# A change to a kernel

A Trainium2 kernel in raw Bass. Each change is traced through the code before it is run; then its result is given, and at the end why.

## The inputs

From the reference program:

~~~python
kernel_name = 'mk_decoder_postln_d1_seqx_r8_e1b203'
~~~

The reference program's inputs, by name, type and shape:

~~~text
x: float32 [1, 1024, 128]
ctx_1024: float32 [1, 6404, 128]
mask_SxS2_ik0: int32 [1024, 6404]
L0_attn_Wq: float32 [128, 128]
L0_attn_bq: float32 [128]
L0_attn_Wk: float32 [128, 8]
L0_attn_bk: float32 [8]
L0_attn_Wv: float32 [128, 8]
L0_attn_bv: float32 [8]
L0_attn_Wo: float32 [128, 128]
L0_attn_bo: float32 [128]
L0_xattn_Wq: float32 [128, 128]
L0_xattn_bq: float32 [128]
L0_xattn_Wk: float32 [128, 128]
L0_xattn_bk: float32 [128]
L0_xattn_Wv: float32 [128, 128]
L0_xattn_bv: float32 [128]
L0_xattn_Wo: float32 [128, 128]
L0_xattn_bo: float32 [128]
L0_ffn_router_w: float32 [8, 128]
L0_ffn_router_b: float32 [8]
L0_ffn_expert_w: float32 [8, 128, 128]
L0_ffn_expert_b: float32 [8, 128]
~~~

## The kernel

This version passes the check below. Parts that the changes do not touch are left out, as marked.

~~~python
from contextlib import ExitStack
from functools import partial
import concourse.bass as bass
from concourse import mybir
F32 = mybir.dt.float32
BF16 = mybir.dt.bfloat16
I32 = mybir.dt.int32
U8 = mybir.dt.uint8
ALU = mybir.AluOpType
ACT = mybir.ActivationFunctionType
AX = mybir.AxisListType
ds = bass.ds
P = 128
D = 128
Q = 1024
QT = Q // P
HEADS = 16
DH = D // HEADS
GH = 2
NG = HEADS // GH
KEYS = 6404
PAIR = 256
NP = -(-KEYS // PAIR)
# ... lines 24 to 27 left out
MIN_PAIRS = 3
SPLIT = 3
SROWS = SPLIT * SPLIT * DH
PEN = SROWS
MAXROW = SROWS + 1
KR = MAXROW + SPLIT
CH = GH * PAIR // P
NBANK = GH * QT * PAIR // 512
E = 8
# ... lines 37 to 39 left out
VW = DH + 1
def decoder_layer(nc, t, out):
    ctx = ExitStack()
    with ctx:
        def sb(name, shape, dt=F32):
            return ctx.enter_context(nc.sbuf_tensor(name, shape, dt))
# ... lines 46 to 52 left out
        xT = sb("xT", [P, Q])
        wq_s, wo_s = sb("wq_s", [P, D]), sb("wo_s", [P, D])
        wq_x, wk_x, wv_x, wo_x = (sb(n, [P, D]) for n in ("wq_x", "wk_x", "wv_x", "wo_x"))
        wk_s, wv_s = sb("wk_s", [P, DH]), sb("wv_s", [P, DH])
        bq_s, bq_x, bk_x = sb("bq_s", [P, 1]), sb("bq_x", [P, 1]), sb("bk_x", [P, 1])
        bk_s = sb("bk_s", [DH, 1])
        bv_s = sb("bv_s", [P, DH])
        bv_x = sb("bv_x", [P, D])
        bo = sb("bo", [P, D])
        ident = sb("ident", [P, P])
        penI = sb("penI", [P, P], BF16)
        ones = sb("ones", [P, P], BF16)
        zrow = sb("zrow", [P, 512], BF16)
        Qs = sb("Qs", [P, HEADS, Q], BF16)
        Kself = sb("Kself", [P, Q], BF16)
        Kx = sb("Kx", [P, 3, GH, KPAD], BF16)
        prob = sb("prob", [P, CH, Q])
        Vs = sb("Vs", [P, Q // P, VW])
        Vx = sb("Vx", [P, NB, HEADS, VW])
        vst = sb("vst", [P, 2, GH, VW])
        real = sb("real", [P, NB])
        ctxs = sb("ctxs", [P, PAIR])
        kf = sb("kf", [P, PAIR])
        kr = sb("kr", [P, PAIR])
        vf = sb("vf", [P, 2, D])
        kp = sb("kp", [P, SPLIT, PAIR], BF16)
        gint = sb("gint", [P, QT, PAIR], I32)
        grow = sb("grow", [P, QT, PAIR], BF16)
        gcol = sb("gcol", [P, QT, PAIR], BF16)
        mx = sb("mx", [P, 2, GH * QT])
        mxt = sb("mxt", [P, GH * QT])
        negm = sb("negm", [GH * QT, P])
        negr = sb("negr", [GH * QT, P])
        mxp = sb("mxp", [GH * QT, SPLIT, P], BF16)
        osb = sb("osb", [P, 512])
        rden = sb("rden", [P, 4, 2 * GH])
        attn = sb("attn", [P, QT, D])
        cnt = sb("cnt", [P, NB])
        lp = sb("lp", [P, 2 * NB], BF16)
        sm = sb("sm", [P, 2, NP])
        down = sb("down", [P, NP])
        steer = sb("steer", [1, 4], I32)
        sc1 = sb("sc1", [P, 8])
        penr = sb("penr", [NB, P], BF16)
        stat = sb("stat", [P, QT, 6])
        mv = sb("mv", [P, QT, 2])
        rstd = sb("rstd", [P, QT])
        eps = sb("eps", [P, 1])
        lg = sb("lg", [P, 6, QT, E])
        rsm = sb("rsm", [P, 4, QT])
# ... lines 103 to 113 stand in the diff
        maskI = [Kx[:, b, :, :].rearrange("p h k -> p (h k)").bitcast(I32) for b in range(2)]
        dead8 = Kx[:, 2, 0, 0:KPAD // 2].bitcast(U8)
        acc8 = Kx[:, 2, 0, KPAD // 2:KPAD].bitcast(U8)
        acc = Kx[:, 2, 1, :]
        we = Kx[:, 0, :, :].rearrange("p h k -> p (h k)")[:, 0:2 * E * D].bitcast(F32) \
            .rearrange("p (e o) -> p e o", e=E)
        qd = dram("qd", [SPLIT, D, Q], BF16)
        ksd = dram("ksd", [SPLIT * DH, Q], BF16)
        kd = dram("kd", [HEADS, SPLIT * DH, KPAD], BF16)
        tail = dram("tail", [1 + SPLIT, KPAD], BF16)
        ST = [ps(f"ST{n}", [P, Q]) for n in range(2)]
        SR_BANK = (0, 1, 2, 0, 1, 2, 0, 1)
        SR_BACK = (2, 2, 4, 3, 3, 3, 3, 3)
        SR = [ps(f"SR{n}", [P, 512]) for n in range(2)]
        O = ps("O", [P, 512])
# ... lines 129 to 144 stand in the diff
        block = ctx.enter_context(nc.Block())
        def kstack(a, g, rows, hh, start, size):
            if a == "s":
                return Kself[0:rows, ds(start, size)]
            return Kx[0:rows, g % 3, hh, ds(start, size)]
        def loop(eng, start, end):
            if isinstance(end, int):
                yield from range(start, end)
            else:
                with eng.Fori(start, end) as i:
                    yield i
        def at(eng, value):
            return value if isinstance(value, int) else eng.snap(value)
        def wait_count(eng, semaphore, value):
            eng.wait_ge(semaphore, value)
            eng.sem_inc(S("passed"), 1)
        def pe_attention(pe, a, n, n1, general):
            rows_r = SROWS if a == "s" else SROWS + 1
            def row_bank(g, U, i, j):
                pe.wait_ge(S(a + "_row_free"), U * NBANK + (j + 3 - SR_BACK[j]))
                hh = j // (NBANK // GH)
                for r in range(2):
                    qt = 2 * (j % (NBANK // GH)) + r
                    o = SR[SR_BANK[j]][:, r * PAIR:(r + 1) * PAIR]
                    mm = nc.tensor.matmul(o, Qs[0:rows_r, GH * g + hh, qt * P:(qt + 1) * P],
                                          kstack(a, g, rows_r, hh, i * PAIR, PAIR),
                                          start=True, stop=not general, skip_group_check=True)
                    if general:
                        mm = nc.tensor.matmul(o, penI[:, :], grow[:, qt, :], start=False, stop=True,
                                              skip_group_check=True)
                mm.then_inc(S(a + "_row_ready"), 1)
# ... lines 176 to 181 left out
            def column(g, T, i, c):
                b, hh = c // GH, c % GH
# ... lines 184 to 186 left out
                for half in range(2):
                    mm = nc.tensor.matmul(ST[c % 2][:, half * 512:(half + 1) * 512],
                                          kstack(a, g, KR, hh, i * PAIR + b * P, P),
                                          Qs[0:KR, GH * g + hh, half * 512:(half + 1) * 512],
                                          start=True, stop=not general, skip_group_check=True)
                    if general:
                        for qt in range(4 * half, 4 * half + 4):
                            mm = nc.tensor.matmul(ST[c % 2][:, qt * P:(qt + 1) * P],
# ... lines 195 to 197 left out
                mm.then_inc(S(a + "_col_ready"), 1)
                if general and c == CH - 1:
                    pe.drain().then_inc(S("gcol_free"), 1)
            def values(T, i, b, back=0):
                pe.wait_ge(S(a + "_exp"), T * CH + (GH * b + GH + 2 - CH * back))
                if a == "x":
                    pe.wait_ge(S("v_staged"), T * 2 + (b + 1 - 2 * back))
                for hh in range(GH):
                    for half in range(2):
                        r = 32 * (2 * hh + half)
                        v = Vs[:, 2 * i + b, :] if a == "s" else vst[:, b, hh, :]
                        mm = nc.tensor.matmul(O[r:r + VW, :], v,
                                              prob[:, GH * b + hh, half * 512:(half + 1) * 512],
                                              start=False, stop=False, skip_group_check=True)
                mm.then_inc(S(a + "_pv"), 1)
            def clear_o(g):
                if g:
                    pe.wait_ge(S(a + "_o_copied"), g)
                nc.tensor.matmul(O[:, :], zrow[:, 0:P], zrow[:, :], start=True, stop=False,
                                 skip_group_check=True)
            def max_turn(g):
                pe.wait_ge(S(a + "_mx"), n1 * (g + 1))
# ... lines 220 to 223 left out
                nc.tensor.transpose(M[0:GH * QT, 0:P], mx[:, g % 2, :], ident[:, :]) \
                    .then_inc(S(a + "_mx_turned"), 1)
            def o_turn(g):
                pe.wait_ge(S(a + "_o_copied"), g + 1)
                pe.wait_ge(S(a + "_mx_copied"), min(g + 2, NG))
                if g:
                    pe.wait_ge(S(a + "_normed"), g)
                for t_ in range(4):
                    mm = nc.tensor.transpose(M[:, t_ * P:(t_ + 1) * P], osb[:, t_ * P:(t_ + 1) * P],
# ... lines 233 to 238 stand in the diff
            row_begin(0)
            for j in range(NBANK):
                row_bank(0, 0, 0, j)
            row_end()
# ... lines 243 to 255 left out
            def step(g, T, i, rg, ri, first=False, last=False):
# ... lines 257 to 266 left out
                if first:
                    rows(1), before(), rows(2)
                    pe.wait_ge(S(f"{a}_max_in{g % 2}"), 16 * SPLIT * (g // 2 + 1))
# ... lines 270 to 300 left out
        def act_attention(act, a, n):
            def step(T):
                for c in range(CH):
                    act.wait_ge(S(a + "_col_ready"), T * CH + (c + 1))
                    if c % GH == 0:
                        act.wait_ge(S(a + "_pv"), T * 2 + (c // GH + 1))
                    nc.scalar.activation(prob[:, c, :], ST[c % 2][:, :], ACT.Exp).then_inc(S(a + "_exp"), 1)
            def copy_o(g):
# ... lines 309 to 311 left out
                nc.scalar.copy(osb[:, :], O[:, :]).then_inc(S(a + "_o_copied"), 1)
# ... lines 313 to 320 left out
        def dve_attention(dve, a, n, n1):
# ... lines 322 to 334 left out
            def split_max(g):
                def chain(ins):
                    parts[0] += 1
                    ins.then_inc(S(a + "_mx_chain"), 1)
                    dve.wait_ge(S(a + "_mx_chain"), parts[0])
                dve.wait_ge(S(a + "_mx_turned"), g + 1)
                if g:
                    dve.wait_ge(S(f"{a}_max_in{(g - 1) % 2}"), 16 * SPLIT * ((g - 1) // 2 + 1))
# ... lines 343 to 351 left out
            def normalise(g):
                dve.wait_ge(S(a + "_o_turned"), g + 1)
                o = M[:, :].rearrange("p (t h f r) -> p t h f r", t=4, h=GH, f=2)
                nc.vector.reciprocal(rden[:, :, :], M[:, :].rearrange("p (t s r) -> p t s r", t=4, s=4)
                                     [:, :, :, DH]).then_inc(S(a + "_rden"), 1)
                dve.wait_ge(S(a + "_rden"), g + 1)
                rd = rden[:, :, :].rearrange("p t (h f) -> p t h f", h=GH)
                for hh in range(GH):
                    for half in range(2):
                        h0 = (GH * g + hh) * DH
                        ins = nc.vector.tensor_tensor(
                            attn[:, 4 * half:4 * half + 4, h0:h0 + DH], o[:, :, hh, half, 0:DH],
                            rd[:, :, hh, half].unsqueeze(2).to_broadcast([P, 4, DH]), ALU.mult)
                ins.then_inc(S(a + "_normed"), 1)
            dve.sem_inc(S(a + "_row_free"), 2)
# ... lines 367 to 374 left out
            for g in range(NG):
                T0 = at(dve, n * g)
                done = at(dve, n1 * (g + 1))
                if g + 1 < NG:
                    row_later(g + 1, at(dve, T0 + n + 1), done + 1)
                if g:
                    normalise(g - 1)
                if g + 1 < NG:
                    for i in loop(dve, 1, n1):
                        row_later(g + 1, at(dve, T0 + n + 1 + i), done + 1 + i)
# ... lines 385 to 391 left out
        def sp_max_rows(sp, a, g):
            sp.wait_ge(S(a + "_mx_parts"), g + 1)
            for k in range(SPLIT):
                sp.dma_start(Qs[MAXROW + k:MAXROW + k + 1, GH * g:GH * (g + 1), :]
                             .rearrange("o h (t f) -> o (h t) f", f=P),
                             mxp[:, k, :]).then_inc(S(f"{a}_max_in{g % 2}"), 16)
        def split3(e, src, rest, parts, chain):
            chain(e.tensor_copy(parts[0], src))
            chain(e.tensor_tensor(rest, src, parts[0], ALU.subtract))
            chain(e.tensor_copy(parts[1], rest))
            chain(e.tensor_tensor(src, rest, parts[1], ALU.subtract))
            chain(e.tensor_copy(parts[2], src))
        def chainer(eng, name):
            n_ = [0]
            def chain(ins):
                n_[0] += 1
                ins.then_inc(S(name), 1)
                eng.wait_ge(S(name), n_[0])
            return chain
        @block.sync
        def _(sp):
# ... lines 413 to 428 stand in the diff
            load(bv_x[:, :], t["bv_x"].rearrange("(o f) -> o f", o=1).to_broadcast([P, D]), "in_w")
            load(wr[:, :], t["wr"], "in_w")
# ... lines 431 to 458 stand in the diff
            p0 = sp.snap(sp.value_load(steer[0:1, 0:1], min_val=0, max_val=NP - MIN_PAIRS))
# ... lines 460 to 476 stand in the diff
                with sp.Fori(0, n) as i:
                    p = sp.snap(nc.s_assert_within(p0 + i, 0, NP - 1))
                    for k in range(SPLIT):
                        sp.dma_start(Kx[k * SPLIT * DH:(k + 1) * SPLIT * DH, g % 3, :, ds(i * PAIR, PAIR)],
                                     kd[GH * g:GH * (g + 1), :, ds(i * PAIR, PAIR)].rearrange("h r k -> r h k")) \
                            .then_inc(S(f"kx_in{g % 3}"), 16)
                    sp.dma_start(Kx[PEN:KR, g % 3, :, ds(i * PAIR, PAIR)],
                                 tail[:, ds(p * PAIR, PAIR)].rearrange("r (o k) -> r o k", o=1)
                                 .to_broadcast([1 + SPLIT, GH, PAIR])) \
                        .then_inc(S(f"kx_in{g % 3}"), 16)
# ... lines 487 to 499 stand in the diff
            sp.wait_ge(S("stored"), 16 * QT)
        @block.gpsimd
        def _(pool):
            g_ = nc.gpsimd
            g_.memset(ident[:, :], 0.0).then_inc(S("cst0"), 1)
            g_.memset(penI[:, :], 0.0).then_inc(S("cst0"), 1)
            g_.memset(real[:, :], 1.0).then_inc(S("cst0"), 1)
            pool.wait_ge(S("cst0"), 3)
            g_.affine_select(out=ident[:, :], in_=ident[:, :], compare_op=ALU.not_equal, fill=1.0, base=0,
                             pattern=[[-1, P]], channel_multiplier=1).then_inc(S("cst"), 1)
            g_.affine_select(out=penI[:, :], in_=penI[:, :], compare_op=ALU.not_equal, fill=PENALTY, base=0,
                             pattern=[[-1, P]], channel_multiplier=1).then_inc(S("cst"), 1)
            g_.affine_select(out=real[:, :], in_=real[:, :], compare_op=ALU.is_ge, fill=0.0, base=-FRONT,
                             pattern=[[P, NB]], channel_multiplier=1).then_inc(S("cst"), 1)
# ... lines 514 to 527 stand in the diff
                pool.wait_ge(S(f"mask_in{q % 2}"), 16 * (q // 2 + 1))
                dst = acc8 if q == 0 else dead8
                for c in range(4):
                    w = slice(c * half, (c + 1) * half)
                    g_.tensor_scalar(dst[:, w], maskI[q % 2][:, w], 0.0, None, ALU.is_equal) \
                        .then_inc(S("mask_used"), 1)
                pool.wait_ge(S("mask_used"), 4 * (q + 1))
                if q:
                    g_.tensor_tensor(acc8.bitcast(I32), acc8.bitcast(I32), dead8.bitcast(I32), ALU.add) \
                        .then_inc(S("mask_added"), 1)
                    pool.wait_ge(S("mask_added"), q)
                if q + 2 < QT:
                    load_mask(q + 2)
            g_.tensor_copy(acc[:, :], acc8).then_inc(S("mask_counts"), 1)
            pool.wait_ge(S("steered"), 1)
# ... lines 543 to 558 stand in the diff
                               .rearrange("p o h d -> p (o h) d")).then_inc(S("v_staged"), 1)
            def gen_fetch(dst, view, U, i):
                wait_count(pool, S(view + "_free"), U + 1)
                pool.dma_start(gint[:, :, :], t["mask"].rearrange("(t p) k -> p t k", p=P)
                               [:, :, ds(i * PAIR, PAIR)]).then_inc(S(view + "_in"), 16)
                wait_count(pool, S(view + "_in"), U * 16 + 16)
                g_.tensor_scalar(dst[:, :, :], gint[:, :, :], 0.0, None, ALU.is_equal) \
                    .then_inc(S(view + "_ready"), 1)
                wait_count(pool, S(view + "_ready"), U + 1)
            def stream(gen):
                if gen:
                    pool.sem_inc(S("grow_free"), 1)
                    pool.sem_inc(S("gcol_free"), 1)
                    with pool.Fori(0, n) as i:
                        gen_fetch(grow, "grow", i, i)
                    gen_fetch(grow, "grow", n, 0)
                def step(g, T, i, gr, ir):
                    if gen:
                        gen_fetch(gcol, "gcol", T, i)
                        if gr < NG:
                            gen_fetch(grow, "grow", pool.snap(T + n + 1), ir)
                    stage_v(g, T, i, 0)
                    stage_v(g, T, i, 1)
                for g in range(NG):
                    T0 = at(pool, n * g)
                    with pool.Fori(0, n1) as i:
                        step(g, pool.snap(T0 + i), i, g + 1, i + 1)
                    step(g, pool.snap(T0 + n1), n1, g + 2, 0)
            wait_count(pool, S("vx_made"), n * 4)
            with pool.If(general == 1):
                stream(True)
# ... lines 590 to 598 stand in the diff
        @block.vector
        def _(dve):
# ... lines 601 to 611 stand in the diff
                    n_[0] += 1
# ... lines 613 to 637 stand in the diff
                                    ALU.subtract, ALU.mult).then_inc(S(a + "_x"), 1)
                dve.wait_ge(S(a + "_xT"), 1)
                v.tensor_copy(xT[:, :], ST[0][:, :]).then_inc(S(a + "_xT_copied"), 1)
            dve.wait_ge(S("counted"), 1)
            ch(v.tensor_copy(cnt[:, :], M[:, 0:NB]))
            ch(v.tensor_scalar(lp[:, 0:NB], cnt[:, :], float(Q), None, ALU.is_lt))
            v.scalar_tensor_tensor(out=lp[:, NB:2 * NB], in0=cnt[:, :], scalar=0.0, in1=lp[:, 0:NB],
                                   op0=ALU.is_gt, op1=ALU.mult).then_inc(S("flags"), 1)
            dve.wait_ge(S("flag_sums"), 1)
# ... lines 647 to 653 stand in the diff
            ch(v.tensor_scalar(sc1[:, 4:5], sc1[:, 1:2], 0.0, None, ALU.is_gt))
            ch(v.tensor_tensor(sc1[:, 5:6], sc1[:, 3:4], sc1[:, 4:5], ALU.max))
            ch(v.tensor_scalar(sc1[:, 6:7], sc1[:, 5:6], float(NP), None, ALU.mult))
            ch(v.tensor_tensor(sc1[:, 6:7], sc1[:, 6:7], sc1[:, 2:3], ALU.max))
            ch(v.tensor_scalar(sc1[:, 6:7], sc1[:, 6:7], float(MIN_PAIRS), None, ALU.max))
            ch(v.tensor_scalar(sc1[:, 7:8], sc1[:, 6:7], -1.0, float(NP), ALU.mult, ALU.add))
            ch(v.tensor_copy(steer[0:1, 0:1], sc1[0:1, 7:8]))
            ch(v.tensor_copy(steer[0:1, 1:2], sc1[0:1, 6:7]))
            ch(v.tensor_scalar(steer[0:1, 3:4], sc1[0:1, 6:7], -1.0, None, ALU.add))
            v.tensor_copy(steer[0:1, 2:3], sc1[0:1, 5:6]).then_inc(S("steered"), 1)
            ch(v.tensor_scalar(sc1[:, 0:1], sc1[:, 5:6], -PENALTY, PENALTY, ALU.mult, ALU.add))
            v.tensor_scalar(penr[:, :], M[0:NB, 192:192 + P], float(Q), sc1[0:NB, 0:1], ALU.is_equal,
                            ALU.mult).then_inc(S("pen_made"), 1)
            dve.wait_ge(S("pen_made"), 1)
            n = dve.snap(dve.value_load(steer[0:1, 1:2], min_val=MIN_PAIRS, max_val=NP))
            n1 = dve.snap(dve.value_load(steer[0:1, 3:4], min_val=MIN_PAIRS - 1, max_val=NP - 1))
# ... lines 670 to 676 stand in the diff
                    blk = dve.snap(nc.s_assert_within((p0 + i) * 2 + b, 0, NB - 1))
                    dst = Vx[:, ds(i * 2 + b, 1), :, :].rearrange("p o h d -> p (o h) d")
                    v.tensor_tensor(vf[:, b, :], ST[1][:, b * D:(b + 1) * D], bv_x[:, :], ALU.add) \
                        .then_inc(S("vf_made"), 1)
                    dve.wait_ge(S("vf_made"), i * 2 + (b + 1))
                    v.tensor_scalar(dst[:, :, 0:DH], vf[:, b, :].rearrange("p (h d) -> p h d", d=DH),
# ... lines 683 to 691 stand in the diff
            L = M[:, 0:QT * E].rearrange("p (t e) -> p t e", e=E)
            def bc(a):
                return a.unsqueeze(2).to_broadcast([P, QT, E])
            ch(v.tensor_tensor(lg[:, 0], L, br[:, :].unsqueeze(1).to_broadcast([P, QT, E]), ALU.add))
            ch(v.tensor_reduce(rsm[:, 0, :], lg[:, 0], AX.X, ALU.max))
            ch(v.tensor_tensor(lg[:, 1], lg[:, 0], bc(rsm[:, 0, :]), ALU.subtract))
            v.tensor_tensor(lg[:, 3], lg[:, 0], bc(rsm[:, 0, :]), ALU.is_equal).then_inc(S("shifted"), 1)
            dve.wait_ge(S("shifted"), 1)
            ch(v.tensor_tensor(lg[:, 3], lg[:, 3], down[:, NP - E:NP].unsqueeze(1).to_broadcast([P, QT, E]), ALU.mult))
            ch(v.tensor_reduce(rsm[:, 1, :], lg[:, 3], AX.X, ALU.max))
            ch(v.tensor_tensor(lg[:, 4], lg[:, 3], bc(rsm[:, 1, :]), ALU.is_equal))
            dve.wait_ge(S("router_exp"), 1)
# ... lines 704 to 723 stand in the diff
                                ALU.subtract, ALU.mult).then_inc(S("out_done"), 1)
        @block.scalar
# ... lines 726 to 733 stand in the diff
            std("s")
            act.wait_ge(S("steered"), 1)
            n = act.snap(act.value_load(steer[0:1, 1:2], min_val=MIN_PAIRS, max_val=NP))
            act.preload_act_table(ACT.Exp)
            act.sem_inc(S("x_exp"), 2)
            act_attention(act, "x", n)
# ... lines 740 to 768 stand in the diff
            pe.sem_inc(S("s_pv"), 2)
            pe_attention(pe, "s", SELF_PAIRS, SELF_PAIRS - 1, False)
            pe.wait_ge(S("s_normed"), NG)
            pe.wait_ge(S("mask_counts"), 1)
            for j in range(NB):
                mm = mmul(M[:, j:j + 1], acc[:, j * P:(j + 1) * P], ones[:, 0:1], start=True, stop=True)
            mm.then_inc(S("counted"), 1)
            pe.wait_ge(S("flags"), 1)
            mmul(M[:, 64:64 + 2 * NB], ones[:, :], lp[:, :], start=True, stop=True)
            nc.tensor.transpose(M[0:NB, 192:192 + P], cnt[:, :], ident[:, :]).then_inc(S("flag_sums"), 1)
            pe.wait_ge(S("steered"), 1)
# ... lines 780 to 785 stand in the diff
                mmul(ST[0][:, 0:PAIR], wk_x[:, :], ctxs[:, :], start=True, stop=True).then_inc(S("x_k_ready"), 1)
                for b in range(2):
                    mm = mmul(ST[1][:, b * D:(b + 1) * D], ctxs[:, b * P:(b + 1) * P], wv_x[:, :],
                              start=True, stop=True)
                mm.then_inc(S("x_v_ready"), 1)
            def project_out(a, w):
# ... lines 792 to 794 left out
                for q in range(QT):
                    mm = nc.tensor.transpose(ST[0][:, q * P:(q + 1) * P], attn[:, q, :], ident[:, :])
                mm.then_inc(S(a + "_aT"), 1)
                pe.wait_ge(S(a + "_aT_copied"), 1)
                for q in range(QT):
                    mm = mmul(ST[1][:, q * D:(q + 1) * D], aT[:, q * P:(q + 1) * P], w[:, :], start=True, stop=True)
                    if q % 4 == 3:
                        mm.then_inc(S(a + "_y"), 1)
                pe.wait_ge(S(a + "_x"), QT)
                for q in range(QT):
                    mm = nc.tensor.transpose(ST[0][:, q * P:(q + 1) * P], x[:, q, :], ident[:, :])
                mm.then_inc(S(a + "_xT"), 1)
# ... lines 807 to 813 stand in the diff
                pe_attention(pe, "x", n, n1, True)
            with pe.Else():
                pe_attention(pe, "x", n, n1, False)
            project_out("x", wo_x)
# ... lines 818 to 837 stand in the diff
    from concourse.bass_utils import run_bass_kernel_spmd
    a = {k: np.asarray(v) for k, v in inputs.items()}
    x, c = a["x"][0], a["ctx_1024"][0]
    front = lambda m: np.concatenate([np.zeros((m.shape[0], FRONT), m.dtype), m], 1)
    laid = {
        "x": x, "xT": x.T, "ctxT": front(c.T), "mask": front(a["mask_SxS2_ik0"]),
        "wq_s": a["L0_attn_Wq"], "wk_s": a["L0_attn_Wk"], "wv_s": a["L0_attn_Wv"], "wo_s": a["L0_attn_Wo"],
        "bq_s": a["L0_attn_bq"], "bk_s": a["L0_attn_bk"], "bv_s": a["L0_attn_bv"], "bo_s": a["L0_attn_bo"],
        "wq_x": a["L0_xattn_Wq"].T, "wk_x": a["L0_xattn_Wk"].T, "wv_x": a["L0_xattn_Wv"].T,
        "wo_x": a["L0_xattn_Wo"].T,
        "bq_x": a["L0_xattn_bq"], "bk_x": a["L0_xattn_bk"], "bv_x": a["L0_xattn_bv"], "bo_x": a["L0_xattn_bo"],
        "wr": a["L0_ffn_router_w"].T, "br": a["L0_ffn_router_b"],
        "we": a["L0_ffn_expert_w"].transpose(2, 0, 1).reshape(D, E * D), "be": a["L0_ffn_expert_b"],
        "countdown": np.arange(NP, 0, -1).astype(np.float32),
# ... lines 852 to 858 left out
    out = nc.dram_tensor("out_0", (Q, D), F32, kind="ExternalOutput").ap()
    decoder_layer(nc, t, out)
    r = run_bass_kernel_spmd(nc, [arrays], core_ids=[0])
    return r.results[0]["out_0"].reshape(1, Q, D)
~~~

## The check

Each version is built for the chip and then run in the instruction-level simulator with its race detector on. The run must end, and the outputs must be finite and agree with the reference within bounds. A version can fail by a data race, a semaphore race, a deadlock, NaN or inf, wrong values, a read of memory that it has not written, or a refusal by the build. The simulator fills memory that was never written with NaN and refuses most reads of bytes that still belong to an earlier tile. The race detector takes semaphore waits and drains, with what follows from them, as order. Queue order serves between TensorE's matmuls and transposes, except in the row-tile case below; on another engine it does not order a compute instruction's write after an earlier compute instruction's read, whatever the distance. It also counts as data races, when nothing orders them, two engines on one PSUM bank and 32-partition quadrant, reads included; two matmuls from different row tiles of one tiling mode into one bank and quadrant; and two Pool instructions in which different Q7 cores both read or both write the same 16 partitions, the cores being counted from each operand's start partition. A wait on an engine's compute instruction covers its earlier compute instructions. Most reads of SBUF or PSUM bytes last written under another tensor's name are refused, padding included.

## Change 1, to the kernel above

~~~diff
--- before.py
+++ after.py
@@ -103,11 +103,10 @@
         wr = sb("wr", [P, E])
         br = sb("br", [P, E])
         be = sb("be", [E, D])
-        coefT = sb("coefT", [E, P])
         qf, qr = prob[:, 0, :], prob[:, 1, :]
         qp = prob[:, 2:4, :].bitcast(BF16)[:, :, :].rearrange("p a q -> p (a q)")[:, 0:SPLIT * Q] \
             .rearrange("p (a q) -> p a q", a=SPLIT)
-        aT = prob[:, 0, :]
+        aT, coefT = prob[:, 0, :], prob[0:E, 1, :]
         kp8 = [m_[0:DH, h * 4:h * 4 + 4, :].rearrange("p a b -> p (a b)") for m_, h in ((grow, 0), (grow, 1), (gcol, 0))]
         kf8 = gint[0:DH, 0:4, :].rearrange("p a b -> p (a b)").bitcast(F32)
         kr8 = gint[0:DH, 4:8, :].rearrange("p a b -> p (a b)").bitcast(F32)
@@ -129,16 +128,16 @@
         M = ps("M", [P, 512])
         SR.append(M)
         sems = {n_: sem(n_) for n_ in (
-            "in_x in_w cst0 cst q_out k_out k_in krow s_k_ready s_k_ev s_k_parts s_v_ready vs_ones vs_made "
+            "in_x in_r bo_added in_w cst0 cst q_out k_out k_in krow s_k_ready s_k_ev s_k_parts s_v_ready vs_ones vs_made "
             "mask_in0 mask_in1 mask_used mask_added mask_counts counted flags flag_sums steered pen_made "
             "ctx_in x_k_ready x_k_ev x_k_parts kd_out x_v_ready vf_made vx_made kx_in0 kx_in1 kx_in2 "
             "v_staged grow_in grow_ready grow_free gcol_in gcol_ready gcol_free dve_chain "
-            "passed bo2 logits shifted router_exp coef coefT coefT_copied y_all y_bias f_res f_var f_std "
+            "passed we_in logits shifted router_exp coef coefT coefT_copied y_all y_bias f_sum f_res f_stats f_var f_std "
             "out_done stored").split()}
         for a_ in "sx":
-            for n_ in ("q_ready q_parts q_in row_ready row_free mx mx_turned mx_copied mx_chain mx_parts "
+            for n_ in ("q_ready q_parts q_in0 q_in row_ready row_free mx mx_turned mx_copied mx_chain mx_parts "
                        "max_in0 max_in1 col_ready exp pv o_copied o_turned rden normed aT aT_copied y res "
-                       "var std x xT xT_copied").split():
+                       "stats var std x xT xT_copied").split():
                 sems[f"{a_}_{n_}"] = sem(f"{a_}_{n_}")
         def S(name):
             return sems[name]
@@ -233,6 +232,8 @@
                                              ident[:, :])
                 mm.then_inc(S(a + "_o_turned"), 1)
             def loaded(g):
+                if g == 1:
+                    pe.wait_ge(S(a + "_q_in"), 16 * 9)
                 if a == "x":
                     pe.wait_ge(S(f"kx_in{g % 3}"), n * (4 * 16 * (g // 3 + 1)))
             loaded(0)
@@ -413,16 +414,36 @@
             def load(dst, src, name):
                 sp.dma_start(dst, src).then_inc(S(name), 16)
             load(xT[:, :], t["xT"], "in_x")
-            load(wq_s[:, :], t["wq_s"], "in_x")
-            load(wk_s[:, :], t["wk_s"], "in_x")
-            load(wv_s[:, :], t["wv_s"], "in_x")
-            load(bq_s[:, :], t["bq_s"].rearrange("(p o) -> p o", o=1), "in_x")
-            load(bk_s[:, :], t["bk_s"].rearrange("(p o) -> p o", o=1), "in_x")
-            load(bv_s[:, :], t["bv_s"].rearrange("(o f) -> o f", o=1).to_broadcast([P, DH]), "in_x")
-            load(x[:, :, :], t["x"].rearrange("(t p) d -> p t d", p=P), "in_w")
-            load(wo_s[:, :], t["wo_s"], "in_w")
-            load(bo[:, :], t["bo_s"].rearrange("(o f) -> o f", o=1).to_broadcast([P, D]), "in_w")
-            for n_, b_ in (("wq_x", wq_x), ("wk_x", wk_x), ("wv_x", wv_x), ("wo_x", wo_x)):
+            load(x[:, :, :], t["x"].rearrange("(t p) d -> p t d", p=P), "in_r")
+            load(bo[:, :], t["bo_s"].rearrange("(o f) -> o f", o=1).to_broadcast([P, D]), "in_r")
+            sp.wait_ge(S("cst"), 7)
+            load(Qs[PEN:PEN + 1, :, :].rearrange("o h q -> o (h q)"), ones[:, :], "krow")
+            for h in range(2):
+                load(Kself[PEN:PEN + 1, h * 512:(h + 1) * 512], zrow[0:1, :], "krow")
+            def stack_q(a, beside=None):
+                base = {"s": 0, "x": 1}[a]
+                for k in range(SPLIT):
+                    sp.wait_ge(S(a + "_q_parts"), 2 * k + 1)
+                    load(qd[k], qp[:, k, :], "q_out")
+                if beside:
+                    beside()
+                sp.wait_ge(S("q_out"), 48 * (base + 1))
+                for name, h0, h1 in (("_q_in0", 0, GH), ("_q_in", GH, HEADS)):
+                    for k in range(SPLIT):
+                        for b in range(SPLIT):
+                            r = (k * SPLIT + b) * DH
+                            load(Qs[r:r + DH, h0:h1, :],
+                                 qd[k].rearrange("(h d) q -> d h q", d=DH)[:, h0:h1, :], a + name)
+                    if name == "_q_in0" and a == "s":
+                        sp.wait_ge(S("k_out"), 48)
+                        for k in range(SPLIT):
+                            load(Kself[k * SPLIT * DH:(k + 1) * SPLIT * DH, :], ksd[:, :], "k_in")
+            def k_out():
+                sp.wait_ge(S("s_k_parts"), 5)
+                for b in range(SPLIT):
+                    load(ksd[b * DH:(b + 1) * DH, :], kp8[b], "k_out")
+            stack_q("s", k_out)
+            for n_, b_ in (("wo_s", wo_s), ("wq_x", wq_x), ("wk_x", wk_x), ("wv_x", wv_x), ("wo_x", wo_x)):
                 load(b_[:, :], t[n_], "in_w")
             load(bq_x[:, :], t["bq_x"].rearrange("(p o) -> p o", o=1), "in_w")
             load(bk_x[:, :], t["bk_x"].rearrange("(p o) -> p o", o=1), "in_w")
@@ -431,28 +452,10 @@
             load(br[:, :], t["br"].rearrange("(o f) -> o f", o=1).to_broadcast([P, E]), "in_w")
             load(be[:, :], t["be"], "in_w")
             load(down[:, :], t["countdown"].rearrange("(o f) -> o f", o=1).to_broadcast([P, NP]), "in_w")
-            sp.wait_ge(S("cst"), 8)
-            for h in range(2):
-                load(Kself[PEN:PEN + 1, h * 512:(h + 1) * 512], zrow[0:1, :], "krow")
             for k in range(SPLIT):
                 load(tail[1 + k, :].rearrange("(a b) -> a b", a=NB), ones[0:NB, :], "krow")
-            def stack_q(a):
-                base = {"s": 0, "x": 1}[a]
-                for k in range(SPLIT):
-                    sp.wait_ge(S(a + "_q_parts"), 2 * k + 1)
-                    load(qd[k], qp[:, k, :], "q_out")
-                sp.wait_ge(S("q_out"), 48 * (base + 1))
-                for k in range(SPLIT):
-                    for b in range(SPLIT):
-                        r = (k * SPLIT + b) * DH
-                        load(Qs[r:r + DH, :, :], qd[k].rearrange("(h d) q -> d h q", d=DH), a + "_q_in")
-            sp.wait_ge(S("s_k_parts"), 5)
-            for b in range(SPLIT):
-                load(ksd[b * DH:(b + 1) * DH, :], kp8[b], "k_out")
-            stack_q("s")
-            sp.wait_ge(S("k_out"), 48)
-            for k in range(SPLIT):
-                load(Kself[k * SPLIT * DH:(k + 1) * SPLIT * DH, :], ksd[:, :], "k_in")
+            sp.wait_ge(S("bo_added"), 1)
+            load(bo[:, :], t["bo_x"].rearrange("(o f) -> o f", o=1).to_broadcast([P, D]), "in_w")
             for g in range(NG):
                 sp_max_rows(sp, "s", g)
             sp.wait_ge(S("steered"), 1)
@@ -460,17 +463,21 @@
             n = sp.snap(sp.value_load(steer[0:1, 1:2], min_val=MIN_PAIRS, max_val=NP))
             sp.wait_ge(S("pen_made"), 1)
             load(tail[0, :].rearrange("(a b) -> a b", a=NB), penr[:, :], "krow")
-            with sp.Fori(0, n) as i:
-                p = sp.snap(nc.s_assert_within(p0 + i, 0, NP - 1))
-                wait_count(sp, S("x_v_ready"), i)
-                sp.dma_start(ctxs[:, :], t["ctxT"][:, ds(p * PAIR, PAIR)]).then_inc(S("ctx_in"), 16)
-                wait_count(sp, S("x_k_parts"), (i + 1) * 5)
+            n1 = sp.snap(sp.value_load(steer[0:1, 3:4], min_val=MIN_PAIRS - 1, max_val=NP - 1))
+            def k_parts_out(i):
+                wait_count(sp, S("x_k_parts"), i * 5 + 5)
                 for b in range(SPLIT):
                     sp.dma_start(kd[:, b * DH:(b + 1) * DH, ds(i * PAIR, PAIR)], kp[:, b, :]) \
                         .then_inc(S("kd_out"), 16)
-                wait_count(sp, S("kd_out"), (i + 1) * 48)
-            stack_q("x")
-            sp.wait_ge(S("krow"), 16 * (2 + SPLIT + 1))
+            sp.dma_start(ctxs[:, :], t["ctxT"][:, ds(p0 * PAIR, PAIR)]).then_inc(S("ctx_in"), 16)
+            with sp.Fori(0, n1) as i:
+                p = sp.snap(nc.s_assert_within(p0 + i + 1, 0, NP - 1))
+                wait_count(sp, S("x_v_ready"), i + 1)
+                sp.dma_start(ctxs[:, :], t["ctxT"][:, ds(p * PAIR, PAIR)]).then_inc(S("ctx_in"), 16)
+                k_parts_out(i)
+            k_parts_out(n1)
+            wait_count(sp, S("kd_out"), n * 48)
+            sp.wait_ge(S("krow"), 16 * (3 + SPLIT + 1))
             def load_k(g):
                 if g >= 3:
                     wait_count(sp, S("x_pv"), n * (2 * (g - 2)) + 2)
@@ -487,13 +494,13 @@
             sp.wait_ge(S("counted"), 1)
             for g in range(3):
                 load_k(g)
+            stack_q("x")
             for g in range(NG):
                 sp_max_rows(sp, "x", g)
                 if g >= 1 and g + 2 < NG:
                     load_k(g + 2)
             sp.wait_ge(S("x_normed"), NG)
-            load(bo[:, :], t["bo_x"].rearrange("(o f) -> o f", o=1).to_broadcast([P, D]), "bo2")
-            load(we, t["we"].rearrange("d (e o) -> d e o", e=E), "bo2")
+            load(we, t["we"].rearrange("d (e o) -> d e o", e=E), "we_in")
             for q in range(QT):
                 sp.wait_ge(S("out_done"), q + 1)
                 load(out.rearrange("(t p) d -> p t d", p=P)[:, q, :], attn[:, q, :], "stored")
@@ -514,14 +521,13 @@
             g_.memset(ones[:, :], 1.0).then_inc(S("cst"), 1)
             g_.memset(zrow[:, :], 0.0).then_inc(S("cst"), 1)
             g_.memset(eps[:, :], EPS).then_inc(S("cst"), 1)
-            pool.wait_ge(S("s_k_ev"), 1)
-            ch = chainer(pool, "s_k_parts")
-            split3(g_, kf8, kr8, [kp8[b] for b in range(SPLIT)], ch)
             half = KPAD // 4
             def load_mask(q):
                 if q >= 2:
                     pool.wait_ge(S("mask_used"), 4 * (q - 1))
                 pool.dma_start(maskI[q % 2], t["mask"][q * P:(q + 1) * P, :]).then_inc(S(f"mask_in{q % 2}"), 16)
+            pool.wait_ge(S("s_q_in"), 16 * 9)
+            pool.wait_ge(S("k_in"), 48)
             load_mask(0)
             load_mask(1)
             for q in range(QT):
@@ -543,16 +549,6 @@
             n = pool.snap(pool.value_load(steer[0:1, 1:2], min_val=MIN_PAIRS, max_val=NP))
             n1 = pool.snap(pool.value_load(steer[0:1, 3:4], min_val=MIN_PAIRS - 1, max_val=NP - 1))
             general = pool.snap(pool.value_load(steer[0:1, 2:3], min_val=0, max_val=1))
-            with pool.Fori(0, n) as i:
-                wait_count(pool, S("x_k_ev"), i + 1)
-                wait_count(pool, S("kd_out"), i * 48)
-                c5 = pool.snap(i * 5)
-                k = [0]
-                def ch(ins):
-                    k[0] += 1
-                    ins.then_inc(S("x_k_parts"), 1)
-                    wait_count(pool, S("x_k_parts"), c5 + k[0])
-                split3(g_, kf[:, :], kr[:, :], [kp[:, b, :] for b in range(SPLIT)], ch)
             def stage_v(g, T, i, b):
                 wait_count(pool, S("x_pv"), T * 2 + (b + 1))
                 g_.tensor_copy(vst[:, b, :, :], Vx[:, ds(i * 2 + b, 1), GH * g:GH * (g + 1), :]
@@ -590,9 +586,11 @@
             with pool.Else():
                 stream(False)
         def layer_norm(dve, a, chain):
+            dve.wait_ge(S(a + "_res"), QT)
             for q in range(QT):
-                dve.wait_ge(S(a + "_res"), q + 1)
-                chain(nc.vector.bn_stats(stat[:, q, :], x[:, q, :]))
+                nc.vector.bn_stats(stat[:, q, :], x[:, q, :]).then_inc(S(a + "_stats"), 1)
+            for q in range(QT):
+                dve.wait_ge(S(a + "_stats"), q + 1)
                 nc.vector.bn_aggr(mv[:, q, :], stat[:, q, :]).then_inc(S(a + "_var"), 1)
             dve.wait_ge(S(a + "_std"), 1)
             chain(nc.vector.reciprocal(rstd[:, :], rstd[:, :]))
@@ -601,11 +599,10 @@
             v = nc.vector
             ch = chainer(dve, "dve_chain")
             v.memset(Kself[64:96, :], 1.0).then_inc(S("cst"), 1)
-            v.memset(Qs[64:96, :, :], 1.0).then_inc(S("cst"), 1)
             v.memset(Vs[:, :, :], 1.0).then_inc(S("vs_ones"), 1)
             def scaled_q(a, bq):
                 dve.wait_ge(S(a + "_q_ready"), 1)
-                dve.wait_ge(S("in_x" if a == "s" else "in_w"), 16 * (7 if a == "s" else 14))
+                dve.wait_ge(S("in_x" if a == "s" else "in_w"), 16 * (7 if a == "s" else 13))
                 ch(v.tensor_scalar(qf, ST[0][:, :], bq[:, 0:1], SCALE, ALU.add, ALU.mult))
                 n_ = [0]
                 def c2(ins):
@@ -613,25 +610,30 @@
                     ins.then_inc(S(a + "_q_parts"), 1)
                     dve.wait_ge(S(a + "_q_parts"), n_[0])
                 split3(v, qf, qr, [qp[:, b, :] for b in range(SPLIT)], c2)
+            scaled_q("s", bq_s)
             dve.wait_ge(S("s_k_ready"), 1)
             v.tensor_scalar(kf8, ST[1][0:DH, :], bk_s[:, 0:1], None, ALU.add).then_inc(S("s_k_ev"), 1)
-            scaled_q("s", bq_s)
+            dve.wait_ge(S("s_k_ev"), 1)
+            split3(v, kf8, kr8, [kp8[b] for b in range(SPLIT)], chainer(dve, "s_k_parts"))
             dve.wait_ge(S("s_v_ready"), 1)
             dve.wait_ge(S("vs_ones"), 1)
             v.tensor_tensor(Vs[:, :, 0:DH], M[:, 0:QT * DH].rearrange("p (b d) -> p b d", d=DH),
                             bv_s[:, :].unsqueeze(1).to_broadcast([P, QT, DH]), ALU.add) \
                 .then_inc(S("vs_made"), 1)
+            dve.wait_ge(S("in_r"), 32)
+            add_bo = lambda: v.tensor_tensor(x[:, :, :], x[:, :, :], bo[:, :].unsqueeze(1)
+                                             .to_broadcast([P, QT, D]), ALU.add)
+            add_bo().then_inc(S("bo_added"), 1)
+            dve.wait_ge(S("bo_added"), 1)
             dve_attention(dve, "s", SELF_PAIRS, SELF_PAIRS - 1)
             def project_out(a):
                 dve.wait_ge(S(a + "_aT"), 1)
                 v.tensor_copy(aT, ST[0][:, :]).then_inc(S(a + "_aT_copied"), 1)
-                dve.wait_ge(S("in_w"), 16 * 14)
-                if a == "x":
-                    dve.wait_ge(S("bo2"), 32)
-                for q in range(QT):
-                    dve.wait_ge(S(a + "_y"), q // 4 + 1)
-                    ch(v.tensor_tensor(x[:, q, :], x[:, q, :], ST[1][:, q * D:(q + 1) * D], ALU.add))
-                    v.tensor_tensor(x[:, q, :], x[:, q, :], bo[:, :], ALU.add).then_inc(S(a + "_res"), 1)
+                for h in range(2):
+                    dve.wait_ge(S(a + "_y"), h + 1)
+                    w = slice(4 * h, 4 * h + 4)
+                    v.tensor_tensor(x[:, w, :], x[:, w, :], ST[1][:, h * 512:(h + 1) * 512]
+                                    .rearrange("p (t d) -> p t d", d=D), ALU.add).then_inc(S(a + "_res"), 4)
                 layer_norm(dve, a, ch)
                 for q in range(QT):
                     v.tensor_scalar(x[:, q, :], x[:, q, :], mv[:, q, 0:1], rstd[:, q:q + 1],
@@ -647,7 +649,7 @@
             ch(v.tensor_reduce(sm[:, 0, :], M[:, 64:64 + NB].rearrange("p (k b) -> p k b", b=2), AX.X, ALU.max))
             ch(v.tensor_reduce(sc1[:, 1:2], M[:, 64 + NB:64 + 2 * NB], AX.X, ALU.max))
             ch(v.tensor_scalar(sm[:, 0, :], sm[:, 0, :], 0.0, None, ALU.is_gt))
-            dve.wait_ge(S("in_w"), 16 * 14)
+            dve.wait_ge(S("in_w"), 16 * 13)
             ch(v.tensor_tensor(sm[:, 1, :], sm[:, 0, :], down[:, :], ALU.mult))
             ch(v.tensor_reduce(sc1[:, 2:3], sm[:, 1, :], AX.X, ALU.max))
             ch(v.tensor_scalar(sc1[:, 3:4], sc1[:, 2:3], 0.0, None, ALU.is_equal))
@@ -670,7 +672,6 @@
             p0 = dve.snap(dve.value_load(steer[0:1, 0:1], min_val=0, max_val=NP - MIN_PAIRS))
             with dve.Fori(0, n) as i:
                 dve.wait_ge(S("x_k_ready"), i + 1)
-                dve.wait_ge(S("x_k_parts"), i * 5)
                 v.tensor_scalar(kf[:, :], ST[0][:, 0:PAIR], bk_x[:, 0:1], None, ALU.add).then_inc(S("x_k_ev"), 1)
                 dve.wait_ge(S("x_v_ready"), i + 1)
                 for b in range(2):
@@ -683,9 +684,20 @@
                                     real[:, ds(blk, 1)], None, ALU.mult).then_inc(S("vx_made"), 1)
                     v.tensor_copy(dst[:, :, DH:DH + 1], real[:, ds(blk, 1)].unsqueeze(1)
                                   .to_broadcast([P, HEADS, 1])).then_inc(S("vx_made"), 1)
+                c5 = dve.snap(i * 5)
+                k_ = [0]
+                def part(ins):
+                    k_[0] += 1
+                    ins.then_inc(S("x_k_parts"), 1)
+                    wait_count(dve, S("x_k_parts"), c5 + k_[0])
+                wait_count(dve, S("x_k_ev"), i + 1)
+                wait_count(dve, S("kd_out"), i * 48)
+                split3(v, kf[:, :], kr[:, :], [kp[:, b, :] for b in range(SPLIT)], part)
                 dve.wait_ge(S("vx_made"), i * 4 + 4)
             project_out("s")
             scaled_q("x", bq_x)
+            dve.wait_ge(S("in_w"), 16 * 13)
+            ch(add_bo())
             dve_attention(dve, "x", n, n1)
             project_out("x")
             dve.wait_ge(S("logits"), 1)
@@ -704,20 +716,27 @@
             ch(v.tensor_reduce(rsm[:, 2, :], lg[:, 2], AX.X, ALU.add))
             ch(v.reciprocal(rsm[:, 3, :], rsm[:, 2, :]))
             v.tensor_tensor(lg[:, 5], lg[:, 4], bc(rsm[:, 3, :]), ALU.mult).then_inc(S("coef"), 1)
-            dve.wait_ge(S("coef"), 1)
-            for q in range(QT):
-                dve.wait_ge(S("coefT"), q + 1)
-                v.tensor_copy(coefT[:, :], M[0:E, 128:128 + P]).then_inc(S("coefT_copied"), 1)
-                dve.wait_ge(S("y_all"), q + 1)
-                dve.wait_ge(S("y_bias"), q + 1)
-                ch(v.tensor_tensor(x[:, q, :], x[:, q, :], M[:, 256:256 + D], ALU.add))
-                for e in range(E):
-                    ins = v.scalar_tensor_tensor(out=x[:, q, :], in0=ST[q % 2][:, e * D:(e + 1) * D],
-                                                 scalar=lg[:, 5, q, e:e + 1], in1=x[:, q, :],
-                                                 op0=ALU.mult, op1=ALU.add)
-                    if e + 1 < E:
-                        ch(ins)
-                ins.then_inc(S("f_res"), 1)
+            for h in range(2):
+                dve.wait_ge(S("y_bias"), h + 1)
+                w = slice(4 * h, 4 * h + 4)
+                ch(v.tensor_tensor(x[:, w, :], x[:, w, :], (M if h else O)[:, :]
+                                   .rearrange("p (t d) -> p t d", d=D), ALU.add))
+            done = 0
+            for u in range(0, 2 * QT, 2):
+                dve.wait_ge(S("y_all"), u + 2)
+                for e in range(E // 2):
+                    for r in range(2):
+                        q = 2 * (u // 4) + r
+                        if done >= 2 and not (e == 0 and u % 4 == 0):
+                            dve.wait_ge(S("f_sum"), done - 1)
+                        col = 4 * ((u // 2) % 2) + e
+                        v.scalar_tensor_tensor(
+                            out=x[:, q, :], in0=ST[(u // 2) % 2][:, r * 512 + e * D:r * 512 + (e + 1) * D],
+                            scalar=lg[:, 5, q, col:col + 1], in1=x[:, q, :],
+                            op0=ALU.mult, op1=ALU.add).then_inc(S("f_sum"), 1)
+                        done += 1
+            dve.wait_ge(S("f_sum"), done)
+            dve.sem_inc(S("f_res"), QT)
             layer_norm(dve, "f", ch)
             for q in range(QT):
                 v.tensor_scalar(attn[:, q, :], x[:, q, :], mv[:, q, 0:1], rstd[:, q:q + 1],
@@ -726,8 +745,15 @@
         def _(act):
             def std(a):
                 act.wait_ge(S(a + "_var"), QT)
-                act.wait_ge(S("cst"), 8)
+                act.wait_ge(S("cst"), 7)
                 nc.scalar.activation(rstd[:, :], mv[:, :, 1], ACT.Sqrt, bias=eps[:, 0:1]).then_inc(S(a + "_std"), 1)
+            act.dma_start(wq_s[:, :], t["wq_s"]).then_inc(S("in_x"), 16)
+            act.dma_start(wk_s[:, :], t["wk_s"]).then_inc(S("in_x"), 16)
+            act.dma_start(wv_s[:, :], t["wv_s"]).then_inc(S("in_x"), 16)
+            act.dma_start(bq_s[:, :], t["bq_s"].rearrange("(p o) -> p o", o=1)).then_inc(S("in_x"), 16)
+            act.dma_start(bk_s[:, :], t["bk_s"].rearrange("(p o) -> p o", o=1)).then_inc(S("in_x"), 16)
+            act.dma_start(bv_s[:, :], t["bv_s"].rearrange("(o f) -> o f", o=1).to_broadcast([P, DH])) \
+                .then_inc(S("in_x"), 16)
             act.preload_act_table(ACT.Exp)
             act.sem_inc(S("s_exp"), 2)
             act_attention(act, "s", SELF_PAIRS)
@@ -740,29 +766,31 @@
             std("x")
             act.wait_ge(S("shifted"), 1)
             nc.scalar.activation(lg[:, 2], lg[:, 1], ACT.Exp).then_inc(S("router_exp"), 1)
+            act.wait_ge(S("coefT"), 1)
+            for h in range(2):
+                nc.scalar.copy(coefT[:, h * 512:(h + 1) * 512], SR[h][0:E, :]).then_inc(S("coefT_copied"), 1)
             std("f")
         @block.tensor
         def _(pe):
             mmul = nc.tensor.matmul
             pe.wait_ge(S("in_x"), 16 * 7)
-            for h in range(2):
-                mm = mmul(ST[1][0:DH, h * 512:(h + 1) * 512], wk_s[:, :], xT[:, h * 512:(h + 1) * 512],
-                          start=True, stop=True)
-            mm.then_inc(S("s_k_ready"), 1)
             def project_q(a, w):
                 for h in range(2):
                     mm = mmul(ST[0][:, h * 512:(h + 1) * 512], w[:, :], xT[:, h * 512:(h + 1) * 512],
                               start=True, stop=True)
                 mm.then_inc(S(a + "_q_ready"), 1)
             project_q("s", wq_s)
+            for h in range(2):
+                mm = mmul(ST[1][0:DH, h * 512:(h + 1) * 512], wk_s[:, :], xT[:, h * 512:(h + 1) * 512],
+                          start=True, stop=True)
+            mm.then_inc(S("s_k_ready"), 1)
             for b in range(Q // P):
                 mm = mmul(M[:, b * DH:(b + 1) * DH], xT[:, b * P:(b + 1) * P], wv_s[:, :], start=True, stop=True)
             mm.then_inc(S("s_v_ready"), 1)
-            pe.wait_ge(S("cst"), 8)
-            pe.wait_ge(S("in_w"), 16 * 14)
+            pe.wait_ge(S("cst"), 7)
             pe.wait_ge(S("vs_made"), 1)
-            pe.wait_ge(S("krow"), 16 * (2 + SPLIT))
-            pe.wait_ge(S("s_q_in"), 16 * 9)
+            pe.wait_ge(S("krow"), 16 * 3)
+            pe.wait_ge(S("s_q_in0"), 16 * 9)
             pe.wait_ge(S("k_in"), 16 * 3)
             pe.wait_ge(S("s_k_ev"), 1)
             pe.wait_ge(S("s_q_parts"), 5)
@@ -780,6 +808,7 @@
             n = pe.snap(pe.value_load(steer[0:1, 1:2], min_val=MIN_PAIRS, max_val=NP))
             n1 = pe.snap(pe.value_load(steer[0:1, 3:4], min_val=MIN_PAIRS - 1, max_val=NP - 1))
             general = pe.snap(pe.value_load(steer[0:1, 2:3], min_val=0, max_val=1))
+            pe.wait_ge(S("in_w"), 16 * 13)
             with pe.Fori(0, n) as i:
                 pe.wait_ge(S("ctx_in"), i * 16 + 16)
                 pe.wait_ge(S("vx_made"), i * 4)
@@ -807,7 +836,7 @@
                 pe.wait_ge(S(a + "_xT_copied"), 1)
             project_out("s", wo_s)
             project_q("x", wq_x)
-            pe.wait_ge(S("x_q_in"), 16 * 9)
+            pe.wait_ge(S("x_q_in0"), 16 * 9)
             pe.wait_ge(S("x_q_parts"), 5)
             pe.sem_inc(S("x_pv"), 2)
             with pe.If(general == 1):
@@ -818,20 +847,26 @@
             for q in range(QT):
                 mm = mmul(M[:, q * E:(q + 1) * E], xT[:, q * P:(q + 1) * P], wr[:, :], start=True, stop=True)
             mm.then_inc(S("logits"), 1)
-            pe.wait_ge(S("bo2"), 32)
-            for q in range(QT):
-                if q >= 2:
-                    pe.wait_ge(S("f_res"), q - 1)
-                for h in range(2):
-                    mm = mmul(ST[q % 2][:, h * 512:(h + 1) * 512], xT[:, q * P:(q + 1) * P],
-                              we[:, 4 * h:4 * h + 4, :].rearrange("p e o -> p (e o)"), start=True, stop=True)
-                mm.then_inc(S("y_all"), 1)
-                pe.wait_ge(S("coef"), 1)
-                if q:
-                    pe.wait_ge(S("f_res"), q)
-                nc.tensor.transpose(M[0:E, 128:128 + P], lg[:, 5, q, :], ident[:, :]).then_inc(S("coefT"), 1)
-                pe.wait_ge(S("coefT_copied"), q + 1)
-                mmul(M[:, 256:256 + D], coefT[:, :], be[:, :], start=True, stop=True).then_inc(S("y_bias"), 1)
+            pe.wait_ge(S("we_in"), 16)
+            for u in range(2 * QT):
+                if u >= 4:
+                    pe.wait_ge(S("f_sum"), 8 * (u // 2 - 1))
+                q, h = 2 * (u // 4) + u % 2, (u // 2) % 2
+                mmul(ST[h][:, (u % 2) * 512:(u % 2 + 1) * 512], xT[:, q * P:(q + 1) * P],
+                     we[:, 4 * h:4 * h + 4, :].rearrange("p e o -> p (e o)"), start=True, stop=True) \
+                    .then_inc(S("y_all"), 1)
+                if u == 3:
+                    pe.wait_ge(S("coef"), 1)
+                    for q in range(QT):
+                        mm = nc.tensor.transpose(SR[q // 4][0:E, (q % 4) * P:(q % 4 + 1) * P], lg[:, 5, q, :],
+                                                 ident[:, :])
+                    mm.then_inc(S("coefT"), 1)
+                    pe.wait_ge(S("coefT_copied"), 2)
+                    for q in range(QT):
+                        o = (M if q >= 4 else O)[:, (q % 4) * D:(q % 4 + 1) * D]
+                        mm = mmul(o, coefT[:, q * P:(q + 1) * P], be[:, :], start=True, stop=True)
+                        if q % 4 == 3:
+                            mm.then_inc(S("y_bias"), 1)
 def kernel(**inputs):
     import numpy as np
     import concourse.bacc as bacc
~~~

### Trace

1. The hunks in order.
- Buffers: `coefT` becomes `prob[0:E, 1, :]`.
- Semaphores: adds `in_r`, `bo_added`, `q_in0`, `stats`, `we_in`, `f_sum`, `f_stats`; drops `bo2`.
- PE `loaded`: at g == 1 waits for `_q_in` 144.
- SP head: ones row of Qs by DMA on `krow`, `stack_q` split by heads, `in_w` reordered, the `tail` and `bo` loads later.
- SP stream: `ctxs` prefetch, `k_parts_out`. `stack_q("x")` moves after `load_k`. `we_in` replaces `bo2`.
- Pool: both K splits leave; mask loads wait for `s_q_in` and `k_in`.
- DVE: K splits arrive, Qs memset leaves, bo added early, residual in halves, expert sum interleaved.
- ACT: six `in_x` loads and the `coefT` copies.
- PE: order of projections, new start waits, expert loop over `u`.

2. `coefT`. ACT writes `coefT[:, h*512:(h+1)*512]` from `SR[h][0:E, :]` after `coefT` >= 1. PE reads it after `coefT_copied` >= 2. The old contents of `prob[:, 1]` were read by PE before those transposes. ACT writes SBUF fp32 from PSUM, and the operands start at partition 0. This closes.

3. The `cst` total. Pool gives three affine_selects and memsets of `ones`, `zrow`, `eps`: 6. DVE gives the Kself memset: 7. All waits say 7. The `in_w` total is wo_s, wq_x, wk_x, wv_x, wo_x, bq_x, bk_x, bv_x, wr, br, be, down: 12, plus the second bo: 13. That matches every wait. `in_x` has xT plus six from ACT: 7. `in_r` has 2, so 32. All four are full-total waits, so no other increment can stand in.

4. Who writes Qs rows 64 to 75 without the memset? Rows 64 to 71 come from `stack_q` (SROWS = 72), row 72 from the `ones` DMA, and rows 73 to 75 from `sp_max_rows` before the column products use KR = 76. The `ones` DMA moves 128*128 = 16384 elements into 16*1024 = 16384. Unequal shapes of equal size already occur with `kp[:, b, :]` into `kd`. Coverage closes, provided that PE really waits for the row-72 DMA.

5. That wait is `pe.wait_ge(S("krow"), 16 * 3)`. The `krow` increments in SP's program order are one Qs load, two Kself loads, then three `load(tail[1 + k, ...], ones[0:NB, :], "krow")`, and later the `penr` load. The old code waited for 16*(2+3) = 80, all increments issued up to that point; `penr` came only after `steered`, which lies behind PE's wait. The new threshold 48 is below the 96 that six loads bring. Can a tail load's increments arrive before PE's wait is met?

6. What SP does between the first three `krow` loads and the tail loads: it waits for `s_q_parts` 1, 3, 5, for `s_k_parts` 5, for `q_out` 48 and `k_out` 48. It issues nine Qs loads before the `k_out` wait, and after it the Kself loads, the other Qs loads and twelve `in_w` loads without a wait. None of these waits reads `krow`. `s_q_parts` and `s_k_parts` need only PE's `s_q_ready` and `s_k_ready`, both incremented before PE's `krow` wait. `bo_added` is waited for after the tail loads. So nothing from PE beyond its `krow` wait holds back the tail loads, and nothing proves the first three complete.

7. Does queue order help? All six go out on SP. The Trainium skill's DMA page states that completion is not FIFO per issuing engine, and that two DMAs in flight sharing one semaphore can satisfy a threshold with the later DMA's increments. Here two first loads (32) and one tail load (16) reach 48 while the third, for instance the 16384-element Qs row, is still in flight. The `[1, ...]` destinations use few engines while the 51-row-like tail source uses others, so completions are not tied together. The wait can be met by different increments. The later SP wait `16 * (3 + SPLIT + 1)` is a full total but comes far too late for PE's self-attention.

8. Do PE's following waits repair it? `s_q_in0` 144 and `k_in` 48 count other DMAs; their completion says nothing about the row-72 loads. `s_k_ev`, `s_q_parts` and `vs_made` are DVE work. The first column products read `Kself[0:76]` and `Qs[0:76]`, row 72 included. The suspicion stands as an unordered semaphore threshold, with a data hazard behind it.

9. The similar split semaphores. `q_in0` gets 3*3 loads and `q_in` nine; both thresholds are 144, full for each pass, and x has its own names. `q_out` 48 is reached before any x load. `k_in` 48 is full. These close.

10. `ctxs` prefetch. First trip: ctx_in 16, PE projects K and V, x_v_ready 1, SP refills, ctx_in 32. PE's wait for 16 precedes x_v_ready 1, so the refill cannot serve it. Middle trip i likewise. Last: `k_parts_out(n1)` runs after n1 trips, giving n times 48 in `kd_out`. DVE waits for `kd_out` i*48 before rewriting `kp`, and SP issues batch i only after `x_k_parts` 5i+5. `ST[0]` is rewritten after `vx_made` 4i, which follows the `kf` write on DVE. No cycle and no early rewrite.

11. bo. DVE reads bo, increments `bo_added`; SP waits for it before reloading. The second `add_bo` follows `in_w` 208, and x was last read by PE transposes covered by `s_xT`. `res` adds 4 twice, reaching QT = 8. `stats` is waited for at q+1 before each bn_aggr. These close.

12. Expert loop. u = 0,1 fill ST[0], u = 2,3 fill ST[1]; u = 4 waits f_sum 8, u = 6 waits 16, u = 14 waits 48. DVE's op number `done` waits `done - 1`, which covers the previous op on the same q, two back. The skipped waits start a fresh pair of q, ordered by the `ch` on the bias add. Bias: O then M, each separate banks; M's logits were read before `coef`. PE at u == 3 waits on `coef`, which needs only logits and `router_exp`. No deadlock.

13. Weighing. Slots, counts and the new pipelines hold. The one fault is `krow` >= 48 on PE: tail loads on the same semaphore are issued with no order against that wait. It lies early in the program and the missing order is there on every schedule, although in timing the first three loads probably land first. The forecast is a semaphore race; an unordered read of row 72 of Qs or Kself is the second form of the same fault.

Verdict before the run: it fails with a semaphore race (chance of passing: 14 in 100).

### Result

The version passed the check.

## Why change 1 passed

A near version deadlocked:

~~~text
DeadlockException: Deadlock detected!
simulate(): machine quiescent with 11 timeline(s) still parked — deadlock:
  The program has branches, so an instruction said to be still to come may never run.
  Core 0: DVE is stuck at I-3542 (TensorScalarPtr, kernel.py:606): in_w (Sem103) is 208 and must be >= 224. Everything found on this core that adds to it has run; SP I-108 (DMACopy, kernel.py:415) is the last in program order.
  Core 0: ACT is stuck at I-5379 (EventSemaphore, just before kernel.py:308): x_col_ready (Sem205) is 0 and must be >= 1. PE I-7911 (Matmult, kernel.py:193) would add 1, but comes 153 instructions after I-7683, where PE is stuck; 191 more instructions would add to it.
[cut]
~~~

From that version to this one:

~~~diff
--- before.py
+++ after.py
@@ -603,5 +603,5 @@
             def scaled_q(a, bq):
                 dve.wait_ge(S(a + "_q_ready"), 1)
-                dve.wait_ge(S("in_x" if a == "s" else "in_w"), 16 * (7 if a == "s" else 14))
+                dve.wait_ge(S("in_x" if a == "s" else "in_w"), 16 * (7 if a == "s" else 13))
                 ch(v.tensor_scalar(qf, ST[0][:, :], bq[:, 0:1], SCALE, ALU.add, ALU.mult))
                 n_ = [0]
~~~

The easiest break was the recounted `in_w` total. In the kernel before the change fourteen loads fed it. The change moves `x` and the first `bo` to `in_r` and adds the later `load(bo[:, :], t["bo_x"]...)`: twelve loads plus one, 13 * 16 = 208. Every wait must drop to that total, including `scaled_q`'s `16 * (7 if a == "s" else 13)`.

The near version kept 14 there. Its message shows the result: DVE is stuck with `in_w` at 208 against 224, and everything found that adds to it has run. ACT's wait on `x_col_ready` is likely downstream: without `scaled_q("x", bq_x)` there are no `x_q_parts`, so SP's `stack_q("x")` and PE's `x_q_in0` wait do not proceed. The deciding rule comes from the code and the message: a threshold above the sum of all increments is never met.

The early `krow` wait of 48 also holds. SP reaches the tail loads only after `sp.wait_ge(S("q_out"), 48 * (base + 1))`. The Trainium skill's DMA page says that each engine's increment is strongly ordered after that engine's earlier writes. The 128-row `qd[k]` loads likely use all 16 engines, so the three earlier `krow` loads have landed. How the checker orders them is not shown.

On a chip. No chip run of this version is shown, and a pass in the simulator leaves that open.

The trace in hindsight. The forecast was wrong. Step 6 listed the `q_out` wait, then concluded that "nothing proves the first three complete" because "None of these waits reads `krow`". It assumed that only a wait on `krow` could prove them done. The printed order shows three `krow` loads, then three 128-partition `qd[k]` loads on the same SP queue, then the wait for 48, then the tail loads. Under the strongly ordered increment of the DMA page, that wait covers the earlier loads if the `qd` loads spread over 16 engines.

Step 7 quoted the not-FIFO warning, whose example is a later DMA on one engine after an earlier one on sixteen; here the later DMAs are the wide ones. Its "two DMAs in flight" case needs both in flight together, which was not established. Its "51-row-like" source is also wrong: `NB` is 2 * 26 = 52, as the pairwise reduce into `NP` columns shows. Its claim that the `[1, ...]` destinations "use few engines" while the tail source "uses others" is unsupported. The DMA page takes the largest count up to 16 that divides the slowest non-size-1 dims of both sides, which is 16 for 128 and 16384. It also puts a narrower HWDGE load on the lowest-numbered engines. Step 8's data hazard is the same claim, and the passing version has those lines. Its statement that completion of the `s_q_in0` loads "says nothing about the row-72 loads" is false by the same argument, because SP issues them only after the `q_out` wait. Steps 3 and 12 recount correctly.

To carry over. When a change moves DMA loads between semaphores, recount each total at every wait; before calling a partial threshold racy, check whether the issuer waited on a later DMA on the same queue using all 16 engines before it issued the remaining increments.
